# A change to a kernel

A Trainium2 kernel in raw Bass. Each change is traced through the code before it is run; then its result is given, and at the end why.

## The inputs

From the reference program:

~~~python
kernel_name = 'mk_prb_d1_jaxref_r8_fab4a4'
_drawn_inputs = setup_inputs
def setup_inputs(seed: int=0):
    np.random.seed(seed)
    _w = jnp.asarray
    def _L0_attn_setup():
        import jax, jax.numpy as jnp
        import numpy as np
        EPS = 1e-08
        GROUPS = 128
        def log_g(x):
            return jnp.where(x >= 0, jnp.log(jax.nn.relu(x) + 0.5 + EPS), -jax.nn.softplus(-x) + EPS)
        def grouped_linear(x, W):
            B, S, D = x.shape
            G = W.shape[0]
            xg = x.reshape(B, S, G, D // G)
            y = jnp.einsum('bsgi,goi->bsgo', xg, W)
            return y.reshape(B, S, -1)
        def parallel_scan_log(log_coeffs, log_values):
            a_star = jnp.cumsum(log_coeffs + EPS, axis=1)
            log_h0_plus_b_star = jax.lax.cumlogsumexp(log_values - a_star, axis=1)
            return jnp.exp(a_star + log_h0_plus_b_star)
        key = jax.random.key(seed)
        k_x, k_f, k_i, k_h = jax.random.split(key, 4)
        B, S, D, H = (4, 1024, 128, 128)
        din_g, dout_g = (D // GROUPS, H // GROUPS)
        fan_in = din_g
        bound = 1.0 / np.sqrt(fan_in)
        x_t = jax.random.normal(k_x, (B, S, D), dtype=jnp.float32)
        Wf = jax.random.uniform(k_f, (GROUPS, dout_g, din_g), jnp.float32, -bound, bound)
        Wi = jax.random.uniform(k_i, (GROUPS, dout_g, din_g), jnp.float32, -bound, bound)
        Wh = jax.random.uniform(k_h, (GROUPS, dout_g, din_g), jnp.float32, -bound, bound)
        return {'x_t': x_t, 'Wf': Wf, 'Wi': Wi, 'Wh': Wh}
    _L0_attn_in = _L0_attn_setup()
    def _L0_ffn_setup():
        import jax, jax.numpy as jnp
        import numpy as np
        TOP_K = 2
        key = jax.random.key(seed)
        ks = jax.random.split(key, 5)
        B, T, D, F, E = (4, 256, 128, 512, 8)
        s = 0.02
        return {'x': jax.random.normal(ks[0], (B, T, D), jnp.float32), 'gate_w': jax.random.normal(ks[1], (D, E), jnp.float32) * s, 'w1': jax.random.normal(ks[2], (E, D, F), jnp.float32) * s, 'w3': jax.random.normal(ks[3], (E, D, F), jnp.float32) * s, 'w2': jax.random.normal(ks[4], (E, F, D), jnp.float32) * s}
    _L0_ffn_in = _L0_ffn_setup()
    _d = {'L0_attn_x_t': _L0_attn_in['x_t'], 'L0_attn_Wf': _L0_attn_in['Wf'], 'L0_attn_Wi': _L0_attn_in['Wi'], 'L0_attn_Wh': _L0_attn_in['Wh'], 'L0_ffn_gate_w': _L0_ffn_in['gate_w'], 'L0_ffn_w1': _L0_ffn_in['w1'], 'L0_ffn_w3': _L0_ffn_in['w3'], 'L0_ffn_w2': _L0_ffn_in['w2']}
    _x0 = _d['L0_attn_x_t']
    _d['L0_attn_x_t'] = jax.random.normal(jax.random.fold_in(jax.random.key(seed), 1), (8, 256, 128), dtype=_x0.dtype)
    del _x0
    return _d
def setup_inputs(seed=0):
    import zlib
    import numpy as np
    out = dict(_drawn_inputs(seed))
    spreads = {}
    factors = {'L0_ffn_gate_w': 8.0,
     'L0_ffn_w1': 8.0,
     'L0_ffn_w3': 8.0,
     'L0_ffn_w2': 8.0,
     'L0_attn_Wf': 6.197,
     'L0_attn_Wi': 5.353}
    for name, (base, spread) in spreads.items():
        noise = np.random.default_rng([zlib.crc32(name.encode()), seed]).standard_normal(out[name].shape)
        drawn = base * np.exp(spread * noise) if base else spread * noise
        out[name] = jnp.asarray(drawn.astype(out[name].dtype))
    for name, factor in factors.items():
        out[name] = (out[name] * factor).astype(out[name].dtype)
    return out
~~~

## The kernel

This version passes the check below. Parts that the changes do not touch are left out, as marked.

~~~python
from contextlib import ExitStack
import concourse.bass as bass
from concourse import mybir
ALU = mybir.AluOpType
ACT = mybir.ActivationFunctionType
AX = mybir.AxisListType
F32 = mybir.dt.float32
F16 = mybir.dt.float16
BF16 = mybir.dt.bfloat16
I32 = mybir.dt.int32
F32R = mybir.dt.float32r
P = 128
TOP_K = 2
LN_EPS = 1e-5
EPS = 1e-8
# ... lines 16 to 21 stand in the diff
    B, S, D = x.shape
    E, _, F = w1.shape
    T = B * S
    NT = T // P
    FC = F // P
# ... lines 27 to 36 stand in the diff
            return ctx.enter_context(nc.sbuf_tensor(name, shape, dt))
# ... lines 38 to 47 stand in the diff
        ident = sb("ident", [P, P])
        before = sb("before", [P, P], BF16)
        ones = sb("ones", [P, P], BF16)
        expert_worth = sb("expert_worth", [P, E])
        block_edge = sb("block_edge", [P, NT])
        block_no = sb("block_no", [P, NB])
        slot_no = sb("slot_no", [P, P], F16)
        token_no1 = sb("token_no1", [P, NT])
# ... lines 56 to 62 stand in the diff
        root = sb("root", [P, NT])
        newton = sb("newton", [P, NT])
        rstd = sb("rstd", [P, NT])
        logits = sb("logits", [P, TOP_K, NT, E])
        hits = sb("hits", [P, NT, E])
        worth = sb("worth", [P, NT, E])
        best_worth = sb("best_worth", [P, NT])
        is_choice = sb("is_choice", [P, TOP_K, NT, E])
# ... lines 71 to 77 stand in the diff
        count = sb("count", [P, E])
        over_edge = sb("over_edge", [P, E, NT])
# ... lines 80 to 85 left out
        slot = sb("slot", [P, NSET])
        slot_i = sb("slot_i", [P, NSET], I32)
# ... lines 88 to 96 stand in the diff
        index = sb("index", [P, NB, 2], I32)
        passed = sb("passed", [1, NB, E])
# ... lines 99 to 123 stand in the diff
        consts_zero = sem("consts_zero")
        consts_ready = sem("consts_ready")
        minus_ready = sem("minus_ready")
        stats_ready = sem("stats_ready")
        moments_ready = sem("moments_ready")
        var_ready = sem("var_ready")
# ... lines 130 to 135 stand in the diff
        logits_ready = sem("logits_ready")
        routing_step = sem("routing_step")
        chosen_ready = sem("chosen_ready")
        counts_ready = sem("counts_ready")
        slot_ready = sem("slot_ready")
# ... lines 141 to 146 stand in the diff
        index_ready = sem("index_ready")
        expert_ready = sem("expert_ready")
        hi_ready = sem("hi_ready")
        lo_ready = sem("lo_ready")
        capped = sem("capped")
        exp_ready = sem("exp_ready")
        ln_ready = sem("ln_ready")
        hid_ready = sem("hid_ready")
        softplus_ready = sem("softplus_ready")
        diff_ready = sem("diff_ready")
        update_ready = sem("update_ready")
# ... lines 158 to 161 left out
        gathered = [sem(f"gathered{j}") for j in range(LOOP)]
        xgT_ps_ready = sem("xgT_ps_ready")
        xg_hi_ready = sem("xg_hi_ready")
        xg_lo_ready = sem("xg_lo_ready")
        gate_done = sem("gate_done")
        up_done = sem("up_done")
        silu_ready = sem("silu_ready")
        hb_ready = sem("hb_ready")
# ... lines 170 to 172 left out
        y_ps_ready = sem("y_ps_ready")
        yb_ready = sem("yb_ready")
        scattered = [sem(f"scattered{j}") for j in range(LOOP)]
        y_back = [sem(f"y_back{q}") for q in range(4)]
        first_added = sem("first_added")
        out_ready = sem("out_ready")
        out_stored = sem("out_stored")
# ... lines 180 to 185 stand in the diff
            return c if g is None else g * LOOP + c
        def need(eng, what, g, c):
            if g is not None:
                eng.wait_ge(what, g * LOOP + (c + 1))
            elif c >= 0:
                eng.wait_ge(what, c + 1)
        def landed(eng, what, g, c):
            turns = c // LOOP + 1
            if g is not None:
                eng.wait_ge(what[c % LOOP], g * 16 + 16 * turns)
            elif c >= 0:
                eng.wait_ge(what[c % LOOP], 16 * turns)
        def run_blocks(eng, body, lead):
            for b in range(lead):
                body(None, b)
            with eng.Fori(0, B) as g:
                for c in range(lead, lead + LOOP):
                    body(g, c)
            for b in range(lead + B * LOOP, NB):
                body(None, b)
        @block.sync
        def _(sp):
            for q in range(4):
                sp.dma_start(xs[:, q * QT:(q + 1) * QT, :], x_rows[:, q * QT:(q + 1) * QT, :]).then_inc(x_in[q], 16)
            sp.dma_start(gate_sb[:, :], gate_w).then_inc(cols_in, 16)
            for n, src in enumerate((Wf, Wi, Wh)):
# ... lines 212 to 218 stand in the diff
                else:
# ... lines 220 to 225 stand in the diff
            for q in range(4):
                for k in range(TOP_K):
                    rows = slice(k * T + q * QT * P, k * T + (q + 1) * QT * P)
                    sp.dma_start(y_back_at[k][:, q * QT:(q + 1) * QT, :],
                                 y_rows[rows, :].rearrange("(t p) d -> p t d", p=P)).then_inc(y_back[q], 16)
            for q in range(4):
                sp.wait_ge(out_ready, q + 1)
                sp.dma_start(out_rows[:, q * QT:(q + 1) * QT, :], base[:, q * QT:(q + 1) * QT, :]
                             ).then_inc(out_stored, 16)
            sp.wait_ge(out_stored, 64)
        @block.gpsimd
        def _(pool):
            nc.gpsimd.memset(ident[:, :], 0.0).then_inc(consts_zero, 1)
            nc.gpsimd.memset(before[:, :], 1.0).then_inc(consts_zero, 1)
            nc.gpsimd.memset(keep_going[:, :, :], 1.0).then_inc(consts_zero, 1)
            nc.gpsimd.memset(ones[:, :], 1.0).then_inc(consts_ready, 1)
            pool.wait_ge(consts_zero, 3)
            nc.gpsimd.affine_select(out=ident[:, :], in_=ident[:, :], compare_op=ALU.not_equal, fill=1.0,
                                    base=0, pattern=[[-1, P]], channel_multiplier=1).then_inc(consts_ready, 1)
            nc.gpsimd.affine_select(out=before[:, :], in_=before[:, :], compare_op=ALU.is_gt, fill=0.0,
                                    base=0, pattern=[[1, P]], channel_multiplier=-1).then_inc(consts_ready, 1)
            nc.gpsimd.memset(keep_going[:, :, 0:1], 0.0).then_inc(consts_ready, 1)
            for tile, pattern, start, per_partition in (
                    (expert_worth[:, :], [[-1, E]], E, 0), (block_edge[:, :], [[P, NT]], 0, 0),
                    (block_no[:, :], [[1, NB]], 0, 0), (slot_no[:, :], [[1, P]], 0, 0),
                    (token_no1[:, :], [[P, NT]], 1, 1), (dump_row[:, :], [[P, NB]], TOP_K * T + 1, 1)):
                nc.gpsimd.iota(tile, pattern, base=start, channel_multiplier=per_partition,
# ... lines 253 to 272 stand in the diff
                need(pool, xgT_ps_ready, None, b - LOOP)
                nc.gpsimd.indirect_dma_start(
                    xg[:, j, :], None, xn_rows, bass.IndirectOffsetOnAxis(ap=index[:, b, 0:1], axis=0)
                ).then_inc(gathered[j], 16)
            def scatter(b):
                need(pool, yb_ready, None, b)
                nc.gpsimd.indirect_dma_start(
                    y_rows, bass.IndirectOffsetOnAxis(ap=index[:, b, 1:2], axis=0), yb[:, b % LOOP, :], None
                ).then_inc(scattered[b % LOOP], 16)
            pool.wait_ge(index_ready, 1)
            pool.wait_ge(xn_stored, 16)
            for b in range(LOOP):
                gather(b)
            pool.wait_ge(index_ready, 2)
            for b in range(NB):
                if b + LOOP < NB:
                    gather(b + LOOP)
                if b >= 2:
                    scatter(b - 2)
            scatter(NB - 2)
            scatter(NB - 1)
        @block.scalar
        def _(act):
# ... lines 296 to 333 stand in the diff
                nc.scalar.activation(xg_hi[:, c % 2, :], xgT_ps, ACT.Copy).then_inc(xg_hi_ready, 1)
            def gate(g, c):
                need(act, gate_done, g, c)
                need(act, hb_ready, g, c - 2)
                nc.scalar.activation(silu[:, c % 2, :], gate_ps[c % 2][:, :], ACT.Silu).then_inc(silu_ready, 1)
            def hT_high(g, c):
# ... lines 340 to 363 stand in the diff
                for t in range(h * HT, (h + 1) * HT):
                    if t % QT == 0:
                        dve.wait_ge(x_in[t // QT], 16)
                    nc.vector.bn_stats(stats[:, t, :], xs[:, t, :]).then_inc(stats_ready, 1)
            def moments_of(h):
                for t in range(h * HT, (h + 1) * HT):
                    dve.wait_ge(stats_ready, t + 1)
                    nc.vector.bn_aggr(moments[:, t, :], stats[:, t, :]).then_inc(moments_ready, 1)
                dve.wait_ge(moments_ready, (h + 1) * HT)
                nc.vector.tensor_scalar(var[:, h * HT:(h + 1) * HT], moments[:, h * HT:(h + 1) * HT, 1], LN_EPS,
                                        None, ALU.add).then_inc(var_ready, 1)
            def normalised(h):
                at = slice(h * HT, (h + 1) * HT)
                dve.wait_ge(root_ready, h + 1)
                nc.vector.reciprocal(rstd[:, at], root[:, at]).then_inc(rstd_step, 1)
                dve.wait_ge(rstd_step, 4 * h + 1)
                nc.vector.tensor_tensor(newton[:, at], rstd[:, at], rstd[:, at], ALU.mult).then_inc(rstd_step, 1)
                dve.wait_ge(rstd_step, 4 * h + 2)
                nc.vector.scalar_tensor_tensor(out=newton[:, at], in0=var[:, at], scalar=-0.5, in1=newton[:, at],
                                               op0=ALU.mult, op1=ALU.mult).then_inc(rstd_step, 1)
                dve.wait_ge(rstd_step, 4 * h + 3)
# ... lines 385 to 392 stand in the diff
            moments_of(0)
            stats_of(1)
# ... lines 395 to 400 stand in the diff
            dve.wait_ge(logits_ready, 4)
            nc.vector.tensor_copy(flat(logits[:, 0, :, :]), logits_ps).then_inc(routing_step, 1)
            dve.wait_ge(routing_step, 1)
            for k in range(TOP_K):
                nc.vector.tensor_reduce(top_logit[:, k, :], logits[:, k, :, :], AX.X, ALU.max
                                        ).then_inc(routing_step, 1)
                dve.wait_ge(routing_step, 6 * k + 2)
                nc.vector.tensor_tensor(hits[:, :, :], logits[:, k, :, :], bcast(top_logit[:, k, :], [[1, NT], [0, E]]),
                                        ALU.is_equal).then_inc(routing_step, 1)
                dve.wait_ge(routing_step, 6 * k + 3)
                nc.vector.tensor_tensor(worth[:, :, :], hits[:, :, :], bcast(expert_worth[:, :], [[0, NT], [1, E]]),
                                        ALU.mult).then_inc(routing_step, 1)
                dve.wait_ge(routing_step, 6 * k + 4)
                nc.vector.tensor_reduce(best_worth[:, :], worth[:, :, :], AX.X, ALU.max).then_inc(routing_step, 1)
                dve.wait_ge(routing_step, 6 * k + 5)
                nc.vector.tensor_tensor(is_choice[:, k, :, :], worth[:, :, :],
                                        bcast(best_worth[:, :], [[1, NT], [0, E]]), ALU.is_equal
                                        ).then_inc(routing_step, 1)
                dve.wait_ge(routing_step, 6 * k + 6)
                if k == 0:
                    nc.vector.scalar_tensor_tensor(out=flat(logits[:, 1, :, :]), in0=flat(is_choice[:, 0, :, :]),
                                                   scalar=MASKED, in1=flat(logits[:, 0, :, :]), op0=ALU.mult,
                                                   op1=ALU.add).then_inc(routing_step, 1)
                    dve.wait_ge(routing_step, 7)
# ... lines 425 to 430 stand in the diff
            dve.wait_ge(routing_step, 13)
            nc.vector.tensor_tensor(over_edge[:, :, :], bcast(count[:, :], [[1, E], [0, NT]]),
                                    bcast(block_edge[:, :], [[0, E], [1, NT]]), ALU.is_gt).then_inc(routing_step, 1)
            dve.wait_ge(routing_step, 15)
            nc.vector.tensor_reduce(blocks[:, :], over_edge[:, :, :], AX.X, ALU.add).then_inc(routing_step, 1)
            dve.wait_ge(routing_step, 16)
            nc.vector.tensor_tensor_scan(blocks_end[:, :], ones[:, 0:E], blocks[:, :], 0.0, ALU.mult, ALU.add).then_inc(routing_step, 1)
            dve.wait_ge(routing_step, 17)
            nc.vector.tensor_tensor(first_block[:, :], blocks_end[:, :], blocks[:, :], ALU.subtract).then_inc(routing_step, 1)
            dve.wait_ge(routing_step, 18)
            nc.vector.tensor_scalar(run_add[:, :, 0], first_block[:, :], float(P), None, ALU.mult).then_inc(routing_step, 1)
# ... lines 442 to 447 left out
            nc.vector.tensor_tensor(slot_of[:, :, :], earlier_ps.rearrange("p (t e) -> p t e", e=E),
                                    tile_base[:, :, :].rearrange("p e t -> p t e"), ALU.add).then_inc(routing_step, 1)
            dve.wait_ge(routing_step, 21)
            nc.vector.tensor_tensor(picked[:, :, :, :].rearrange("p k t e -> p k (t e)"),
                                    is_choice[:, :, :, :].rearrange("p k t e -> p k (t e)"),
                                    bcast(slot_of[:, :, :], [[0, TOP_K], [1, NT * E]]), ALU.mult).then_inc(routing_step, 1)
            dve.wait_ge(routing_step, 22)
            nc.vector.tensor_reduce(slot[:, :].rearrange("p (k t) -> p k t", k=TOP_K), picked[:, :, :, :],
                                    AX.X, ALU.add).then_inc(routing_step, 1)
# ... lines 457 to 459 left out
            nc.vector.tensor_scalar(slot_row_i[:, :], slot_i[:, :], P - 1, None, ALU.bitwise_and).then_inc(slot_ready, 1)
# ... lines 461 to 473 stand in the diff
                                        ).then_inc(in_row_ready, 1)
            nc.vector.tensor_tensor(passed[:, :, :], bcast(block_no[0:1, :], [[1, NB], [0, E]]),
                                    bcast(first_block[0:1, :], [[0, NB], [1, E]]), ALU.is_ge).then_inc(routing_step, 1)
            dve.wait_ge(routing_step, 26)
# ... lines 478 to 487 stand in the diff
            nc.vector.scalar_tensor_tensor(out=empty[:, :], in0=any1[:, :], scalar=0.0, in1=dump_row[:, :],
                                           op0=ALU.is_equal, op1=ALU.mult).then_inc(routing_step, 1)
            nc.vector.scalar_tensor_tensor(out=dest_a[:, :], in0=any1[:, :], scalar=-1.0, in1=second[:, :],
# ... lines 491 to 509 stand in the diff
                nc.vector.tensor_tensor(xg_lo[:, c % 2, :], xgT_ps, xg_hi[:, c % 2, :].bitcast(F32), ALU.subtract
                                        ).then_inc(xg_lo_ready, 1)
            def gated(g, c):
# ... lines 513 to 541 stand in the diff
                tiles = bass.ds(r * (S // P), S // P)
                nc.vector.tensor_tensor(base[:, tiles, :], h_ps.rearrange("p (t d) -> p t d", d=D), xs[:, tiles, :],
# ... lines 544 to 549 stand in the diff
                if g is not None and c % LOOP == 2:
                    scanned(g)
                if g is not None and c % LOOP == 0:
                    added(g)
# ... lines 554 to 590 stand in the diff
            logits_of(3)
            pe.wait_ge(chosen_ready, 1)
            picks = chosen[:, :, :].rearrange("p t e -> p (t e)")
            nc.tensor.matmul(earlier_ps, before[:, :], picks, start=True, stop=True)
            nc.tensor.matmul(total_ps, ones[:, :], picks, start=True, stop=True).then_inc(counts_ready, 1)
            pe.wait_ge(in_block_ready, 1)
            for k in range(TOP_K):
                for t in range(NT):
                    pe.wait_ge(in_row_ready, k * NT + t + 1)
# ... lines 600 to 625 stand in the diff
                for f in range(FC):
# ... lines 627 to 641 stand in the diff
                for t in range(S // P):
# ... lines 643 to 665 stand in the diff
    import numpy as _np
# ... lines 667 to 682 left out
~~~

## The check

Each version is built for the chip and then run in the instruction-level simulator with its race detector on. The run must end, and the outputs must be finite and agree with the reference within bounds. A version can fail by a data race, a semaphore race, a deadlock, NaN or inf, wrong values, a read of memory that it has not written, or a refusal by the build. The simulator fills memory that was never written with NaN and refuses most reads of bytes that still belong to an earlier tile.

## Change 1, to the kernel above

~~~diff
--- before.py
+++ after.py
@@ -16,6 +16,8 @@
 LOOP = 4
 GATE_CAP = 40.0
 MASKED = -3.0e38
+WARM_START = 110
+WARM_BLOCKS = 30
 def bcast(ap, pattern, offset=0):
     return bass.AP(ap.tensor, ap.offset + offset, [list(ap.ap[0])] + pattern)
 def mixed_layer(nc, x, Wf, Wi, Wh, gate_w, w1, w3, w2, out):
@@ -27,10 +29,10 @@
     NSET = TOP_K * NT
     NB = T * TOP_K // P + E - 1
     assert D == P and T <= 2 ** 11 and 2 * LOOP < NB and S == 2 * P
-    HALF = NT // 2
+    ROW = D + TOP_K
     x_rows = x.rearrange("b (h p) d -> p (b h) d", p=P)
     out_rows = out.rearrange("b (h p) d -> p (b h) d", p=P)
-    xn_rows = nc.dram_tensor("xn_rows", [T, D], F32).ap()
+    xn_rows = nc.dram_tensor("xn_rows", [T, ROW], F32).ap()
     y_rows = nc.dram_tensor("y_rows", [(TOP_K * NT + NB) * P, D], F32).ap()
     with ExitStack() as ctx:
         def sb(name, shape, dt=F32):
@@ -38,10 +40,9 @@
         def sem(name):
             return ctx.enter_context(nc.semaphore(name))
         W1, W3, W2 = 0, 1, 2
-        HALVES = 2
-        raw = sb("raw", [P, 3, E * F])
-        hi = sb("hi", [P, 3 * E * F], F32R)
-        lo = sb("lo", [P, 3 * E * F], F32R)
+        HI, LO = 0, 1
+        split = sb("split", [P, 2, 3 * E * F], F32R)
+        raw = split[:, LO, :].bitcast(F32)
         gate_sb = sb("gate_sb", [P, E])
         gru_cols = sb("gru_cols", [P, 3])
         minus_cols = sb("minus_cols", [P, 3])
@@ -56,7 +57,7 @@
         dump_row = sb("dump_row", [P, NB])
         keep_going = sb("keep_going", [P, E, NT])
         xs = sb("xs", [P, NT, D])
-        xn = sb("xn", [P, NT, D])
+        xn = sb("xn", [P, NT, ROW])
         stats = sb("stats", [P, NT, 6])
         moments = sb("moments", [P, NT, 2])
         var = sb("var", [P, NT])
@@ -71,7 +72,6 @@
         chosen = sb("chosen", [P, NT, E], BF16)
         top_logit = sb("top_logit", [P, TOP_K, NT])
         picked = sb("picked", [P, TOP_K, NT, E])
-        share = sb("share", [P, TOP_K, NT])
         gap = sb("gap", [P, NT])
         gap_exp = sb("gap_exp", [P, NT])
         gap_sum = sb("gap_sum", [P, NT])
@@ -88,9 +88,11 @@
         slot_block = sb("slot_block", [P, NSET], I32)
         slot_row_i = sb("slot_row_i", [P, NSET], I32)
         slot_row = sb("slot_row", [P, NSET])
+        in_row = sb("in_row", [P, NSET, P], F16)
         in_block = sb("in_block", [P, NSET, NB], F16)
         inv1 = sb("inv1", [P, TOP_K, NB])
         second = sb("second", [P, NB])
+        is_first = sb("is_first", [P, NB])
         any1 = sb("any1", [P, NB])
         empty = sb("empty", [P, NB])
         dest_a = sb("dest_a", [P, NB])
@@ -99,25 +101,27 @@
         expert_f = sb("expert_f", [1, NB])
         expert_at = sb("expert_at", [1, NB], I32)
         xnT = sb("xnT", [P, T])
-        f_part = xn[:, :, :].rearrange("p t d -> p (t d)")
-        base = xn
+        f_part = sb("f_part", [P, T])
+        base = xn[:, :, 0:D]
         i_part = sb("i_part", [P, T])
-        hid = raw[:, W1, 0:T]
-        relu_seq, keep_seq, value_seq, h_seq = (raw[:, W3, n * S:(n + 1) * S] for n in range(4))
-        xg = sb("xg", [P, LOOP, D])
+        hid = sb("hid", [P, T])
+        relu_seq, keep_seq, value_seq, h_seq = (sb(f"{what}_seq", [P, S]) for what in ("relu", "keep", "value", "h"))
+        xg = sb("xg", [P, LOOP, ROW])
         xg_hi = sb("xg_hi", [P, 2, P], F32R)
         xg_lo = sb("xg_lo", [P, 2, P], F32R)
-        silu, hb = (raw[:, W1, T + n * 2 * F:T + (n + 1) * 2 * F].rearrange("p (j f) -> p j f", j=2) for n in range(2))
+        silu = sb("silu", [P, 2, F])
+        hb = sb("hb", [P, 2, F])
         hT_hi = sb("hT_hi", [P, 2, F], F32R)
         hT_lo = sb("hT_lo", [P, 2, F], F32R)
+        slot_share = sb("slot_share", [P, 2])
         yb = sb("yb", [P, LOOP, D])
-        in_row = raw[:, W1, T:2 * T].bitcast(F16).rearrange("p (s r) -> p s r", r=P)
-        y_back_at = [raw[:, W2, k * T:(k + 1) * T].rearrange("p (t d) -> p t d", d=D) for k in range(TOP_K)]
+        y_back_at = [raw[:, k * T:(k + 1) * T].rearrange("p (t d) -> p t d", d=D) for k in range(TOP_K)]
         bank = [ctx.enter_context(nc.psum_tensor(f"bank{n}", [P, 512], F32)) for n in range(8)]
         gate_ps, up_ps, hT_ps = bank[0:2], bank[2:4], bank[4]
-        xgT_ps, y_ps, h_ps = bank[5][:, 0:P], bank[6][:, 0:P], bank[7][:, 0:S]
+        xgT_ps, y_ps, h_ps = bank[5][:, 0:P], bank[6][:, 0:2 * P], bank[7][:, 0:S]
         logits_ps, earlier_ps, total_ps = (bank[n][:, 0:NT * E] for n in (4, 5, 6))
         inverse_ps = bank[7][:, 0:TOP_K * NB]
+        idle_ps = bank[7][:, 2 * P:3 * P]
         x_in = [sem(f"x_in{q}") for q in range(4)]
         cols_in = sem("cols_in")
         raw_in = [sem(f"raw_in{n}") for n in range(6)]
@@ -130,6 +134,7 @@
         root_ready = sem("root_ready")
         rstd_step = sem("rstd_step")
         xn_ready = sem("xn_ready")
+        xn_rest_ready = sem("xn_rest_ready")
         xn_stored = sem("xn_stored")
         xnT_ps_ready = sem("xnT_ps_ready")
         xnT_ready = sem("xnT_ready")
@@ -141,6 +146,7 @@
         gap_ready = sem("gap_ready")
         gap_exp_ready = sem("gap_exp_ready")
         share_step = sem("share_step")
+        slot_share_ready = sem("slot_share_ready")
         in_row_ready = sem("in_row_ready")
         in_block_ready = sem("in_block_ready")
         inverse_ready = sem("inverse_ready")
@@ -180,6 +186,7 @@
         block = ctx.enter_context(nc.Block())
         QT = NT // 4
         HT = NT // 2
+        OWN = HT - 3
         RAW = 4 * F
         NCONST = 10
         def number(g, c):
@@ -212,7 +219,7 @@
                 sp.dma_start(gru_cols[:, n:n + 1], src.rearrange("g o i -> g (o i)")).then_inc(cols_in, 16)
             for n in range(6):
                 experts = slice(n % 2 * 4, n % 2 * 4 + 4)
-                dst = raw[:, n // 2, n % 2 * RAW:(n % 2 + 1) * RAW]
+                dst = raw[:, n * RAW:(n + 1) * RAW]
                 if n // 2 == W2:
                     sp.dma_start(dst.rearrange("p (e c d) -> p e c d", e=4, c=FC),
                                  w2[experts].rearrange("e (c p) d -> p e c d", p=P)).then_inc(raw_in[n], 16)
@@ -220,6 +227,8 @@
                     sp.dma_start(dst.rearrange("p (e f) -> p e f", e=4),
                                  (w1, w3)[n // 2][experts].rearrange("e p f -> p e f")).then_inc(raw_in[n], 16)
             sp.wait_ge(xn_ready, 2)
+            sp.wait_ge(xn_rest_ready, 2)
+            sp.wait_ge(share_step, 3)
             sp.dma_start(xn_rows.rearrange("(t p) d -> p t d", p=P), xn[:, :, :]).then_inc(xn_stored, 16)
             for b in range(NB - LOOP, NB):
                 landed(sp, scattered, None, b)
@@ -253,20 +262,18 @@
                                allow_small_or_imprecise_dtypes=True).then_inc(consts_ready, 1)
             pool.wait_ge(cols_in, 64)
             nc.gpsimd.tensor_scalar(minus_cols[:, :], gru_cols[:, :], -1.0, None, ALU.mult).then_inc(minus_ready, 1)
-            pool.wait_ge(xnT_ready, 4)
-            pool.wait_ge(minus_ready, 1)
-            pool.wait_ge(xn_stored, 16)
-            for n, part in enumerate((f_part, i_part[:, :])):
-                nc.gpsimd.tensor_scalar(part, xnT[:, :], minus_cols[:, n:n + 1], GATE_CAP, ALU.mult,
-                                        ALU.min).then_inc(capped, 1)
+            for h in range(2):
+                pool.wait_ge(rstd_step, 4 * h + 4)
+                for t in range(h * HT + OWN, (h + 1) * HT):
+                    last = nc.gpsimd.tensor_scalar(xn[:, t, 0:D], xs[:, t, :], moments[:, t, 0:1], rstd[:, t:t + 1],
+                                                   ALU.subtract, ALU.mult)
+                last.then_inc(xn_rest_ready, 1)
             def low_part(n):
                 pool.wait_ge(hi_ready, n + 1)
                 at = slice(n * RAW, (n + 1) * RAW)
-                nc.gpsimd.tensor_tensor(lo[:, at], raw[:, n // 2, n % 2 * RAW:(n % 2 + 1) * RAW],
-                                        hi[:, at].bitcast(F32), ALU.subtract).then_inc(lo_ready, 1)
-            low_part(0)
-            low_part(1)
-            for n in range(2, 6):
+                nc.gpsimd.tensor_tensor(split[:, LO, at], raw[:, n * RAW:(n + 1) * RAW],
+                                        split[:, HI, at].bitcast(F32), ALU.subtract).then_inc(lo_ready, 1)
+            for n in range(6):
                 low_part(n)
             def gather(b):
                 j = b % LOOP
@@ -296,38 +303,40 @@
             nc.scalar.preload_act_table(ACT.Sqrt)
             def high_part(n):
                 act.wait_ge(raw_in[n], 16)
-                nc.scalar.activation(hi[:, n * RAW:(n + 1) * RAW], raw[:, n // 2, n % 2 * RAW:(n % 2 + 1) * RAW],
+                nc.scalar.activation(split[:, HI, n * RAW:(n + 1) * RAW], raw[:, n * RAW:(n + 1) * RAW],
                                      ACT.Copy).then_inc(hi_ready, 1)
             def turned(q):
                 act.wait_ge(xnT_ps_ready, q + 1)
                 nc.scalar.activation(xnT[:, q * QT * P:(q + 1) * QT * P], bank[q][:, :], ACT.Copy
                                      ).then_inc(xnT_ready, 1)
-            for h in range(2):
+            def std_of(h):
                 act.wait_ge(var_ready, h + 1)
                 nc.scalar.activation(root[:, h * HT:(h + 1) * HT], var[:, h * HT:(h + 1) * HT], ACT.Sqrt
                                      ).then_inc(root_ready, 1)
+            std_of(0)
+            std_of(1)
             nc.scalar.preload_act_table_set("natural_log_exp_and_others")
-            for q in range(4):
-                turned(q)
+            turned(0)
+            turned(1)
             high_part(0)
-            high_part(1)
-            act.wait_ge(capped, 1)
-            nc.scalar.activation(f_part, f_part, ACT.Exp).then_inc(exp_ready, 1)
-            act.wait_ge(capped, 2)
-            nc.scalar.activation(i_part[:, :], i_part[:, :], ACT.Exp).then_inc(exp_ready, 1)
-            act.wait_ge(exp_ready, 1)
-            nc.scalar.activation(f_part, f_part, ACT.Ln, bias=1.0).then_inc(ln_ready, 1)
-            act.wait_ge(exp_ready, 2)
-            nc.scalar.activation(i_part[:, :], i_part[:, :], ACT.Ln, bias=1.0).then_inc(ln_ready, 1)
+            turned(2)
+            turned(3)
+            for n in range(1, 4):
+                high_part(n)
             act.wait_ge(gap_ready, 1)
             nc.scalar.activation(gap_exp[:, :], gap[:, :], ACT.Exp).then_inc(gap_exp_ready, 1)
-            for n in range(2, 6):
-                high_part(n)
+            high_part(4)
+            high_part(5)
+            act.wait_ge(capped, 8)
+            for part in (f_part[:, :], i_part[:, :]):
+                nc.scalar.activation(part, part, ACT.Exp).then_inc(exp_ready, 1)
+            for n, part in enumerate((f_part[:, :], i_part[:, :])):
+                act.wait_ge(exp_ready, n + 1)
+                nc.scalar.activation(part, part, ACT.Ln, bias=1.0).then_inc(ln_ready, 1)
             act.wait_ge(xnT_ready, 4)
-            act.wait_ge(lo_ready, 1)
-            nc.scalar.activation(hid, xnT[:, :], ACT.Sigmoid, scale=gru_cols[:, 2:3]).then_inc(hid_ready, 1)
+            nc.scalar.activation(hid[:, :], xnT[:, :], ACT.Sigmoid, scale=gru_cols[:, 2:3]).then_inc(hid_ready, 1)
             act.wait_ge(diff_ready, 1)
-            nc.scalar.activation(i_part[:, :], f_part, ACT.Sigmoid).then_inc(update_ready, 1)
+            nc.scalar.activation(i_part[:, :], f_part[:, :], ACT.Sigmoid).then_inc(update_ready, 1)
             def xg_high(g, c):
                 need(act, xgT_ps_ready, g, c)
                 need(act, up_done, g, c - 2)
@@ -340,24 +349,16 @@
                 need(act, hT_ps_ready, g, c)
                 need(act, y_ps_ready, g, c - 2)
                 nc.scalar.activation(hT_hi[:, c % 2, :], hT_ps[:, :], ACT.Copy).then_inc(hT_hi_ready, 1)
-            def result(g, c):
-                need(act, y_ps_ready, g, c)
-                landed(act, scattered, g, c - LOOP)
-                nc.scalar.activation(yb[:, c % LOOP, :], y_ps, ACT.Copy).then_inc(yb_ready, 1)
             def act_block(g, c):
                 if g is not None or c < NB - 1:
                     xg_high(g, c + 1)
                 gate(g, c)
                 if g is not None or c > 0:
                     hT_high(g, c - 1)
-                if g is not None or c > 1:
-                    result(g, c - 2)
             nc.scalar.preload_act_table(ACT.Silu)
             xg_high(None, 0)
-            run_blocks(act, act_block, LOOP + 2)
+            run_blocks(act, act_block, LOOP + 1)
             hT_high(None, NB - 1)
-            result(None, NB - 2)
-            result(None, NB - 1)
         @block.vector
         def _(dve):
             def stats_of(h):
@@ -385,8 +386,8 @@
                 nc.vector.scalar_tensor_tensor(out=rstd[:, at], in0=newton[:, at], scalar=1.5, in1=rstd[:, at],
                                                op0=ALU.add, op1=ALU.mult).then_inc(rstd_step, 1)
                 dve.wait_ge(rstd_step, 4 * h + 4)
-                for t in range(h * HT, (h + 1) * HT):
-                    last = nc.vector.tensor_scalar(xn[:, t, :], xs[:, t, :], moments[:, t, 0:1], rstd[:, t:t + 1],
+                for t in range(h * HT, h * HT + OWN):
+                    last = nc.vector.tensor_scalar(xn[:, t, 0:D], xs[:, t, :], moments[:, t, 0:1], rstd[:, t:t + 1],
                                                    ALU.subtract, ALU.mult)
                 last.then_inc(xn_ready, 1)
             stats_of(0)
@@ -395,6 +396,15 @@
             normalised(0)
             moments_of(1)
             normalised(1)
+            def capped_gates(q):
+                dve.wait_ge(xnT_ready, q + 1)
+                at = slice(q * QT * P, (q + 1) * QT * P)
+                for n, part in enumerate((f_part, i_part)):
+                    nc.vector.tensor_scalar(part[:, at], xnT[:, at], minus_cols[:, n:n + 1], GATE_CAP, ALU.mult,
+                                            ALU.min).then_inc(capped, 1)
+            dve.wait_ge(minus_ready, 1)
+            for q in range(3):
+                capped_gates(q)
             def flat(tile):
                 return tile.rearrange("p t e -> p (t e)")
             dve.wait_ge(consts_ready, NCONST)
@@ -425,6 +435,7 @@
             nc.vector.tensor_tensor(chosen[:, :, :], is_choice[:, 0, :, :], is_choice[:, 1, :, :], ALU.add
                                     ).then_inc(chosen_ready, 1)
             nc.vector.tensor_tensor(gap[:, :], top_logit[:, 1, :], top_logit[:, 0, :], ALU.subtract).then_inc(gap_ready, 1)
+            capped_gates(3)
             dve.wait_ge(counts_ready, 1)
             nc.vector.tensor_reduce(count[:, :], total_ps.rearrange("p (t e) -> p e t", e=E), AX.X, ALU.add).then_inc(routing_step, 1)
             nc.vector.tensor_copy(run_add[:, :, 1:NT], total_ps.rearrange("p (t e) -> p e t", e=E)[:, :, 0:NT - 1]).then_inc(routing_step, 1)
@@ -461,13 +472,18 @@
             nc.vector.tensor_scalar(slot_block[:, :], slot_i[:, :], 7, None, ALU.logical_shift_right).then_inc(slot_ready, 1)
             dve.wait_ge(slot_ready, 2)
             nc.vector.tensor_copy(slot_row[:, :], slot_row_i[:, :]).then_inc(slot_ready, 1)
+            dve.wait_ge(gap_exp_ready, 1)
+            nc.vector.tensor_scalar(gap_sum[:, :], gap_exp[:, :], 1.0, None, ALU.add).then_inc(share_step, 1)
+            dve.wait_ge(share_step, 1)
+            nc.vector.reciprocal(xn[:, :, D], gap_sum[:, :]).then_inc(share_step, 1)
+            dve.wait_ge(share_step, 2)
+            nc.vector.tensor_tensor(xn[:, :, D + 1], xn[:, :, D], gap_exp[:, :], ALU.mult).then_inc(share_step, 1)
             nc.vector.tensor_tensor(in_block[:, :, :], bcast(slot_block[:, :], [[1, NSET], [0, NB]]),
                                     bcast(block_no[:, :], [[0, NSET], [1, NB]]), ALU.is_equal).then_inc(routing_step, 1)
             dve.wait_ge(routing_step, 25)
             nc.vector.tensor_tensor(in_block[:, :, :].rearrange("p (k t) b -> p k t b", k=TOP_K),
                                     in_block[:, :, :].rearrange("p (k t) b -> p k t b", k=TOP_K),
                                     bcast(token_no1[:, :], [[0, TOP_K], [1, NT], [0, NB]]), ALU.mult).then_inc(in_block_ready, 1)
-            dve.wait_ge(lo_ready, 2)
             dve.wait_ge(slot_ready, 3)
             for n in range(NSET):
                 nc.vector.tensor_scalar(in_row[:, n, :], slot_no[:, :], slot_row[:, n:n + 1], None, ALU.is_equal
@@ -478,10 +494,16 @@
             nc.vector.tensor_reduce(expert_f[:, :], passed[:, :, :], AX.X, ALU.add).then_inc(routing_step, 1)
             dve.wait_ge(routing_step, 27)
             nc.vector.tensor_scalar(expert_at[:, :], expert_f[:, :], float(F), -float(F), ALU.mult, ALU.add).then_inc(expert_ready, 1)
+            def softplus(n, part):
+                dve.wait_ge(ln_ready, n + 1)
+                nc.vector.scalar_tensor_tensor(out=part, in0=xnT[:, :], scalar=minus_cols[:, n:n + 1],
+                                               in1=part, op0=ALU.mult, op1=ALU.max).then_inc(softplus_ready, 1)
+            softplus(0, f_part[:, :])
             dve.wait_ge(inverse_ready, 1)
             nc.vector.tensor_copy(inv1[:, :, :].rearrange("p k b -> p (k b)"), inverse_ps).then_inc(routing_step, 1)
             dve.wait_ge(routing_step, 28)
             nc.vector.tensor_tensor(any1[:, :], inv1[:, 0, :], inv1[:, 1, :], ALU.add).then_inc(routing_step, 1)
+            nc.vector.tensor_scalar(is_first[:, :], inv1[:, 1, :], 0.0, None, ALU.is_equal)
             nc.vector.tensor_scalar(second[:, :], inv1[:, 1, :], 0.0, float(T), ALU.is_gt, ALU.mult).then_inc(routing_step, 1)
             dve.wait_ge(routing_step, 30)
             nc.vector.tensor_scalar(index[:, :, 0], any1[:, :], -1.0, 0.0, ALU.add, ALU.max).then_inc(index_ready, 1)
@@ -491,19 +513,16 @@
                                            op0=ALU.add, op1=ALU.add).then_inc(routing_step, 1)
             dve.wait_ge(routing_step, 32)
             nc.vector.tensor_tensor(index[:, :, 1], dest_a[:, :], empty[:, :], ALU.add).then_inc(index_ready, 1)
-            dve.wait_ge(minus_ready, 1)
-            for n, part in enumerate((f_part, i_part[:, :])):
-                dve.wait_ge(ln_ready, n + 1)
-                nc.vector.scalar_tensor_tensor(out=part, in0=xnT[:, :], scalar=minus_cols[:, n:n + 1],
-                                               in1=part, op0=ALU.mult, op1=ALU.max).then_inc(softplus_ready, 1)
+            softplus(1, i_part[:, :])
             dve.wait_ge(softplus_ready, 2)
-            nc.vector.tensor_tensor(f_part, f_part, i_part[:, :], ALU.subtract).then_inc(diff_ready, 1)
-            dve.wait_ge(gap_exp_ready, 1)
-            nc.vector.tensor_scalar(gap_sum[:, :], gap_exp[:, :], 1.0, None, ALU.add).then_inc(share_step, 1)
-            dve.wait_ge(share_step, 1)
-            nc.vector.reciprocal(share[:, 0, :], gap_sum[:, :]).then_inc(share_step, 1)
-            dve.wait_ge(share_step, 2)
-            nc.vector.tensor_tensor(share[:, 1, :], share[:, 0, :], gap_exp[:, :], ALU.mult).then_inc(share_step, 1)
+            nc.vector.tensor_tensor(f_part[:, :], f_part[:, :], i_part[:, :], ALU.subtract).then_inc(diff_ready, 1)
+            def share_of(g, c):
+                landed(dve, gathered, g, c)
+                need(dve, hb_ready, g, c - 2)
+                nc.vector.scalar_tensor_tensor(out=slot_share[:, c % 2:c % 2 + 1], in0=xg[:, c % LOOP, D:D + 1],
+                                               scalar=is_first[:, bass.ds(number(g, c), 1)],
+                                               in1=xg[:, c % LOOP, D + 1:D + 2], op0=ALU.mult, op1=ALU.max
+                                               ).then_inc(slot_share_ready, 1)
             def xg_low(g, c):
                 need(dve, xg_hi_ready, g, c)
                 need(dve, up_done, g, c - 2)
@@ -513,29 +532,36 @@
                 need(dve, up_done, g, c)
                 need(dve, silu_ready, g, c)
                 need(dve, hT_ps_ready, g, c - 2)
-                nc.vector.tensor_tensor(hb[:, c % 2, :], silu[:, c % 2, :], up_ps[c % 2][:, :], ALU.mult
-                                        ).then_inc(hb_ready, 1)
+                need(dve, slot_share_ready, g, c)
+                nc.vector.scalar_tensor_tensor(out=hb[:, c % 2, :], in0=silu[:, c % 2, :],
+                                               scalar=slot_share[:, c % 2:c % 2 + 1], in1=up_ps[c % 2][:, :],
+                                               op0=ALU.mult, op1=ALU.mult).then_inc(hb_ready, 1)
             def hT_low(g, c):
                 need(dve, hT_hi_ready, g, c)
                 need(dve, y_ps_ready, g, c - 2)
                 nc.vector.tensor_tensor(hT_lo[:, c % 2, :], hT_ps[:, :], hT_hi[:, c % 2, :].bitcast(F32), ALU.subtract
                                         ).then_inc(hT_lo_ready, 1)
+            def result(g, c):
+                need(dve, y_ps_ready, g, c)
+                landed(dve, scattered, g, c - LOOP)
+                nc.vector.tensor_reduce(yb[:, c % LOOP, :], y_ps.rearrange("p (n d) -> p d n", n=2), AX.X, ALU.add
+                                        ).then_inc(yb_ready, 1)
             def gated_update(r):
                 seq = bass.ds(r * S, S)
-                nc.vector.tensor_scalar(relu_seq, xnT[:, seq], gru_cols[:, 2:3], 0.0, ALU.mult, ALU.max
+                nc.vector.tensor_scalar(relu_seq[:, :], xnT[:, seq], gru_cols[:, 2:3], 0.0, ALU.mult, ALU.max
                                         ).then_inc(seq_step, 1)
-                nc.vector.tensor_scalar(keep_seq, i_part[:, seq], -1.0 - EPS, 1.0 + EPS, ALU.mult, ALU.add
+                nc.vector.tensor_scalar(keep_seq[:, :], i_part[:, seq], -1.0 - EPS, 1.0 + EPS, ALU.mult, ALU.add
                                         ).then_inc(seq_step, 1)
                 dve.wait_ge(seq_step, r * 4 + 2)
-                nc.vector.scalar_tensor_tensor(out=value_seq, in0=hid[:, seq], scalar=0.5 + EPS, in1=relu_seq,
+                nc.vector.scalar_tensor_tensor(out=value_seq[:, :], in0=hid[:, seq], scalar=0.5 + EPS, in1=relu_seq[:, :],
                                                op0=ALU.min, op1=ALU.add).then_inc(seq_step, 1)
             def scanned(r):
                 seq = bass.ds(r * S, S)
                 dve.wait_ge(seq_step, r * 4 + 3)
-                nc.vector.tensor_tensor(value_seq, value_seq, i_part[:, seq], ALU.mult
+                nc.vector.tensor_tensor(value_seq[:, :], value_seq[:, :], i_part[:, seq], ALU.mult
                                         ).then_inc(seq_step, 1)
                 dve.wait_ge(seq_step, r * 4 + 4)
-                nc.vector.tensor_tensor_scan(h_seq, keep_seq, value_seq, 0.0, ALU.mult, ALU.add
+                nc.vector.tensor_tensor_scan(h_seq[:, :], keep_seq[:, :], value_seq[:, :], 0.0, ALU.mult, ALU.add
                                              ).then_inc(h_seq_ready, 1)
             def added(r):
                 dve.wait_ge(h_ps_ready, r + 1)
@@ -544,6 +570,7 @@
                                         ALU.add).then_inc(base_ready, 1)
             def dve_block(g, c):
                 if g is not None or c < NB - 1:
+                    share_of(g, c + 1)
                     xg_low(g, c + 1)
                 if g is not None and c % LOOP == 1:
                     gated_update(g)
@@ -554,37 +581,44 @@
                 gated(g, c)
                 if g is not None or c > 0:
                     hT_low(g, c - 1)
+                if g is not None or c > 1:
+                    result(g, c - 2)
             dve.wait_ge(hid_ready, 1)
             dve.wait_ge(update_ready, 1)
+            share_of(None, 0)
             xg_low(None, 0)
-            run_blocks(dve, dve_block, LOOP + 1)
+            run_blocks(dve, dve_block, LOOP + 2)
             hT_low(None, NB - 1)
-            dve.wait_ge(share_step, 3)
+            result(None, NB - 2)
+            result(None, NB - 1)
             dve.wait_ge(base_ready, B)
             for q in range(4):
+                tiles = slice(q * QT, (q + 1) * QT)
                 dve.wait_ge(y_back[q], 32)
-                for k in range(TOP_K):
-                    if k == 1:
-                        dve.wait_ge(first_added, q + 1)
-                    for t in range(q * QT, (q + 1) * QT):
-                        last = nc.vector.scalar_tensor_tensor(out=base[:, t, :], in0=y_back_at[k][:, t, :],
-                                                              scalar=share[:, k, t:t + 1], in1=base[:, t, :],
-                                                              op0=ALU.mult, op1=ALU.add)
-                    last.then_inc(first_added if k == 0 else out_ready, 1)
+                nc.vector.tensor_tensor(base[:, tiles, :], base[:, tiles, :], y_back_at[0][:, tiles, :], ALU.add
+                                        ).then_inc(first_added, 1)
+                dve.wait_ge(first_added, q + 1)
+                nc.vector.tensor_tensor(base[:, tiles, :], base[:, tiles, :], y_back_at[1][:, tiles, :], ALU.add
+                                        ).then_inc(out_ready, 1)
         @block.tensor
         def _(pe):
             pe.wait_ge(consts_ready, NCONST)
             pe.wait_ge(cols_in, 64)
+            def stay_warm(count):
+                for _ in range(count):
+                    nc.tensor.matmul(idle_ps, ones[:, :], before[:, :], start=True, stop=True)
             def logits_of(q):
                 pe.wait_ge(xnT_ready, q + 1)
                 for t in range(q * QT, (q + 1) * QT):
                     last = nc.tensor.matmul(logits_ps[:, t * E:(t + 1) * E], xnT[:, t * P:(t + 1) * P], gate_sb[:, :],
                                             start=True, stop=True)
                 last.then_inc(logits_ready, 1)
+            stay_warm(WARM_START)
             for q in range(4):
                 pe.wait_ge(xn_ready, q // 2 + 1)
+                pe.wait_ge(xn_rest_ready, q // 2 + 1)
                 for t in range(q * QT, (q + 1) * QT):
-                    last = nc.tensor.transpose(bank[q][:, (t % QT) * P:(t % QT + 1) * P], xn[:, t, :], ident[:, :])
+                    last = nc.tensor.transpose(bank[q][:, (t % QT) * P:(t % QT + 1) * P], xn[:, t, 0:D], ident[:, :])
                 last.then_inc(xnT_ps_ready, 1)
                 if q > 0:
                     logits_of(q - 1)
@@ -600,26 +634,26 @@
                     last = nc.tensor.matmul(inverse_ps[:, k * NB:(k + 1) * NB], in_row[:, k * NT + t, :],
                                             in_block[:, k * NT + t, :], start=(t == 0), stop=(t == NT - 1))
             last.then_inc(inverse_ready, 1)
+            stay_warm(WARM_BLOCKS)
             def weights_of(g, c):
                 return pe.value_load(expert_at[0:1, bass.ds(number(g, c), 1)], min_val=0, max_val=(E - 1) * F)
-            def product(out_ps, x_hi, x_lo, at, width, start, stop):
-                nc.tensor.matmul(out_ps, x_hi, hi[:, bass.ds(at, width)], start=start, stop=False)
-                nc.tensor.matmul(out_ps, x_hi, lo[:, bass.ds(at, width)], start=False, stop=False)
-                return nc.tensor.matmul(out_ps, x_lo, hi[:, bass.ds(at, width)], start=False, stop=stop)
+            def weights(part, at, width):
+                return split[:, part, bass.ds(at, width)]
+            def product(out_ps, j, at):
+                nc.tensor.matmul(out_ps, xg_hi[:, j, :], weights(HI, at, F), start=True, stop=False)
+                nc.tensor.matmul(out_ps, xg_hi[:, j, :], weights(LO, at, F), start=False, stop=False)
+                return nc.tensor.matmul(out_ps, xg_lo[:, j, :], weights(HI, at, F), start=False, stop=True)
             def turn_x(g, c):
                 landed(pe, gathered, g, c)
                 need(pe, xg_lo_ready, g, c - 1)
-                nc.tensor.transpose(xgT_ps, xg[:, c % LOOP, :], ident[:, :]).then_inc(xgT_ps_ready, 1)
-            def up(g, c):
+                nc.tensor.transpose(xgT_ps, xg[:, c % LOOP, 0:D], ident[:, :]).then_inc(xgT_ps_ready, 1)
+            def up(g, c, at):
                 j = c % 2
-                at = weights_of(g, c)
                 need(pe, xg_lo_ready, g, c)
                 need(pe, silu_ready, g, c - 2)
                 need(pe, hb_ready, g, c - 2)
-                product(gate_ps[j][:, :], xg_hi[:, j, :], xg_lo[:, j, :], at + W1 * E * F, F, True, True
-                        ).then_inc(gate_done, 1)
-                product(up_ps[j][:, :], xg_hi[:, j, :], xg_lo[:, j, :], at + W3 * E * F, F, True, True
-                        ).then_inc(up_done, 1)
+                product(gate_ps[j][:, :], j, at + W1 * E * F).then_inc(gate_done, 1)
+                product(up_ps[j][:, :], j, at + W3 * E * F).then_inc(up_done, 1)
             def turn_h(g, c):
                 need(pe, hb_ready, g, c)
                 need(pe, hT_lo_ready, g, c - 1)
@@ -627,15 +661,17 @@
                     last = nc.tensor.transpose(hT_ps[:, f * P:(f + 1) * P], hb[:, c % 2, f * P:(f + 1) * P],
                                                ident[:, :])
                 last.then_inc(hT_ps_ready, 1)
-            def down(g, c):
+            def down(g, c, at):
                 j = c % 2
-                at = weights_of(g, c)
                 need(pe, hT_lo_ready, g, c)
                 need(pe, yb_ready, g, c - 1)
                 for f in range(FC):
                     rows = slice(f * P, (f + 1) * P)
-                    last = product(y_ps, hT_hi[:, j, rows], hT_lo[:, j, rows], at + (W2 * E * F + f * D), D,
-                                   f == 0, f == FC - 1)
+                    w_at = at + (W2 * E * F + f * D)
+                    nc.tensor.matmul(y_ps.rearrange("p (n d) -> p n d", n=2), hT_hi[:, j, rows],
+                                     split[:, :, bass.ds(w_at, D)], start=(f == 0), stop=False)
+                    last = nc.tensor.matmul(y_ps[:, P:2 * P], hT_lo[:, j, rows], weights(HI, w_at, D),
+                                            start=False, stop=(f == FC - 1))
                 last.then_inc(y_ps_ready, 1)
             def turn_seq(r):
                 pe.wait_ge(h_seq_ready, r + 1)
@@ -643,23 +679,28 @@
                     last = nc.tensor.transpose(h_ps[:, t * P:(t + 1) * P], h_seq[:, t * P:(t + 1) * P], ident[:, :])
                 last.then_inc(h_ps_ready, 1)
             def pe_block(g, c):
+                if g is not None or c > 1:
+                    turn_h(g, c - 2)
+                if g is not None or c > 2:
+                    down_at = weights_of(g, c - 3)
+                up_at = weights_of(g, c)
+                if g is not None or c > 2:
+                    down(g, c - 3, down_at)
                 if g is not None or c < NB - 1:
                     turn_x(g, c + 1)
-                up(g, c)
+                up(g, c, up_at)
                 if g is not None and c % LOOP == 3:
                     turn_seq(g)
-                if g is not None or c > 0:
-                    turn_h(g, c - 1)
-                if g is not None or c > 1:
-                    down(g, c - 2)
             pe.wait_ge(expert_ready, 1)
             pe.wait_ge(index_ready, 1)
             pe.wait_ge(lo_ready, 6)
             turn_x(None, 0)
             run_blocks(pe, pe_block, LOOP)
+            turn_h(None, NB - 2)
+            down(None, NB - 3, weights_of(None, NB - 3))
             turn_h(None, NB - 1)
-            down(None, NB - 2)
-            down(None, NB - 1)
+            down(None, NB - 2, weights_of(None, NB - 2))
+            down(None, NB - 1, weights_of(None, NB - 1))
 _INS = ['L0_attn_x_t', 'L0_attn_Wf', 'L0_attn_Wi', 'L0_attn_Wh', 'L0_ffn_gate_w', 'L0_ffn_w1', 'L0_ffn_w3', 'L0_ffn_w2']
 _OUTS = [((8, 256, 128), 'float32')]
 def kernel(**inputs):
~~~

### Trace

1. The diff, in order.
- Constants: `WARM_START = 110`, `WARM_BLOCKS = 30`.
- `ROW = D + TOP_K` = 130: `xn`, `xn_rows` and `xg` rows widen by two share columns.
- `raw`, `hi`, `lo` become `split` [P, 2, 12288] F32R, with `raw` a view of its LO half.
- `share` goes. `in_row`, `is_first`, `f_part`, `hid`, the four sequence tiles, `silu`, `hb` and `slot_share` become tiles of their own.
- `y_back_at` moves to raw columns 0 to 4095. `y_ps` widens to 256 columns of bank 6. `idle_ps` is bank 7, columns 256 to 383.
- New semaphores: `xn_rest_ready`, `slot_share_ready`.
- SP: two more waits before the store of `xn`.
- Pool: three tiles per half are normalised there, the capping leaves, and `low_part` works in place.
- ACT: reordered; `result` leaves.
- DVE: capping, shares, `is_first`, `share_of`, a scaled `hb`, `result` as a reduce, and a shorter tail.
- PE: `stay_warm` twice, a joined `down`, and a block order that is one stage later.

2. Space. `raw`, `hi` and `lo` took 3 × 49152 = 147456 bytes per partition; `split` takes 98304. New tiles: `f_part` 8192, `hid` 8192, sequences 4096, `silu` and `hb` 8192, `in_row` 8192, the wider rows about 160, so about 37 KB against 49152 freed. This closes.

3. Normalisation. With NT = 16, HT = 8 and OWN = 5, DVE writes tiles 0 to 4 and 8 to 12, Pool 5 to 7 and 13 to 15. Pool waits `rstd_step` 4 and then 8, which follow `moments` and `rstd`. All its operands are in SBUF. PE and SP wait for both `xn_ready` and `xn_rest_ready`. The share columns are written by DVE before `share_step` 3, on which SP waits. All 130 columns are therefore written before the store.

4. Is a split half read before it is ready? `high_part(n)` waits `raw_in[n]`, `low_part(n)` waits `hi_ready` n+1, and PE waits `lo_ready` 6. The in-place subtraction reads and writes the same element positions. `y_back_at` reuses LO columns 0 to 4095 after SP has waited for the last four scatters, which follow `yb_ready` and so PE's last products. Closed.

5. Do the early waits form a cycle? `gap_ready` comes from DVE before `capped_gates(3)`, and ACT's `gap_exp` needs only DMA loads and `xnT` before it. `capped` reaches 2 × 4 = 8 without anything from ACT later than `xnT_ready` 4. `ln_ready` 1 then frees `softplus(0)`. `diff_ready` and `update_ready` follow in order. No cycle.

6. Is `is_first` ordered without an increment? It follows `any1`, which raises `routing_step` to 29, and `second` follows it with 30. DVE then executes `dve.wait_ge(routing_step, 30)`. The Trainium skill states that the VectorE queue is strict FIFO, and a held instruction waits for earlier ones; `second`, the next instruction in that FIFO, completes before the wait passes. The reader `share_of` comes many waits later. No failure is drawn from this.

7. Block pipeline at c = 5. PE runs `turn_h(3)`, `down(2)`, `turn_x(6)`, `up(5)`. DVE runs `share_of(6)`, `xg_low(6)`, `gated(5)`, `hT_low(4)`, `result(3)`. `gated(5)` needs `hT_ps_ready` of 3, issued before `up(5)`. `hT_low(4)` needs `turn_h(4)`, the first item of PE block 6, which needs `hb` 4 and `hT_lo` 3, both earlier. `result(3)` needs `down(3)` in PE block 6, which needs `yb` 2 from DVE block 4. At the end PE runs `turn_h(NB - 2)`, `down(NB - 3)`, `turn_h(NB - 1)` and the last two downs, matching DVE's tail. No deadlock.

8. `down`: the first matmul writes 256 columns of bank 6 and clears its bits at f = 0. The second adds x_lo·hi to columns 128 to 255. The reduce adds the halves: hi·hi + hi·lo + lo·hi. Columns 0 to 127 never get `stop=True`, but `last_mm` has no effect on the chip by the PSUM page. Values hold.

9. `stay_warm(WARM_START)` writes bank 7 before anything else uses it. It waits for `consts_ready` 10, so `ones` and `before` are written. Closed.

10. Does `stay_warm(WARM_BLOCKS)` meet a reader of bank 7? `inverse_ps = bank[7][:, 0:TOP_K * NB]` is columns 0 to 45, since NB = 2048·2/128 + 7 = 39 gives TOP_K·NB = 78; the range is corrected to columns 0 to 77. `last.then_inc(inverse_ready, 1)` comes first, and then 30 matmuls write `idle_ps` in the same bank, on all 128 partitions, with no wait between them. DVE does `dve.wait_ge(inverse_ready, 1)` and copies `inverse_ps` to `inv1`. PE's next wait, `expert_ready`, stands after those 30 matmuls, and it would not cover the copy anyway. Nothing orders the copy against the writes. Columns differ, but the Trainium skill's PSUM page says a TensorE write and a VectorE read in one bank and quadrant at once collide at disjoint columns too. `softplus(0)` may delay the copy by chance, but supplies no order. This is a bank conflict.

11. `xg` has a new reader. `share_of` on DVE reads `xg[:, c % LOOP, D:D + 1]`, yet `gather(b)` still waits only `need(pool, xgT_ps_ready, None, b - LOOP)`. Trip b = 0 in Pool's loop: `gather(4)` overwrites slot 0 once `xgT_ps_ready` is 1 and `index_ready` is 2. `turn_x(0)` needs `expert_ready`, `index_ready` 1, `lo_ready` 6 and `gathered[0]`, none of which follows `share_of(0)`. DVE reaches `share_of(0)` only after `softplus(1)`, `diff_ready`, `hid_ready` and `update_ready`, all after `index_ready` 2. No scatter has been issued yet, so no `yb_ready` wait orders the two. The DMA write and the DVE read of slot 0 are unordered, and block 4's share may be read for block 0.

12. Trip b = 1: `gather(5)` needs `turn_x(1)`, hence `xg_lo` 0, which follows `share_of(0)` but not `share_of(1)`. Unordered again. Trip b = 3: `scatter(0)` came before, waiting `yb_ready` 1 from DVE block 2, after `share_of(3)`; that closes, and later trips likewise. Only the first three reuses are exposed.

13. Remaining: `slot_share[c % 2]` is rewritten after `hb_ready` of c - 2, which closes. `base` aliases `xn`, written after a gather that followed `xn_stored`; this closes.

14. Ranking. The bank 7 overlap is met first; the unordered refill of `xg` slots 0 to 2 follows and holds even if the detector compares bytes only. Both are accesses nothing orders. The forecast is a data race; wrong shares would be its consequence.

Verdict before the run: it fails with a data race (chance of passing: 4 in 100).

### Result

The version failed with a data race.

~~~text
PsumBankConflict: PSUM bank conflict (core 0): DVE READ(bank7) and the earlier PE WRITE(bank7) both use PSUM bank 7, partitions 0-31, and nothing orders them: the earlier instruction is PE instruction #202 and engine DVE is only synchronized with PE instructions through #176.
Prior Instruction I-1356 :  PE Matmult out=[dt.float32@bank7_set+256:[[512, 128], [1, 128]]] in=[dt.bfloat16@before_set:[[128, 128], [1, 128]], dt.bfloat16@ones_set:[[128, 128], [1, 128]]] start_tensor_calc=True stop_tensor_calc=True tile_size=(128, 128) tile_position=(0, 0) 
Current Instruction I-807 : DVE TensorCopy wait:S[inverse_ready]>=1 out=[dt.float32@inv1_set:[[78, 128], [1, 78]]] in=[dt.float32@bank7_set:[[512, 128], [1, 78]]]  update:S[routing_step]++1
~~~

## Trying a fix

Step 10 found this: I-1356, PE #202, is a `WARM_BLOCKS` matmul at `bank7_set+256`, and I-807 is the `inv1` copy, ordered only through #176. `bank[3]` is free at both warm-ups. Step 11's `xg` refill and a misplaced sequence phase are mended too.

~~~diff
--- before.py
+++ after.py
@@ -122,5 +122,5 @@
         logits_ps, earlier_ps, total_ps = (bank[n][:, 0:NT * E] for n in (4, 5, 6))
         inverse_ps = bank[7][:, 0:TOP_K * NB]
-        idle_ps = bank[7][:, 2 * P:3 * P]
+        idle_ps = bank[3][:, 0:P]
         x_in = [sem(f"x_in{q}") for q in range(4)]
         cols_in = sem("cols_in")
@@ -279,4 +279,5 @@
                 j = b % LOOP
                 need(pool, xgT_ps_ready, None, b - LOOP)
+                need(pool, slot_share_ready, None, b - LOOP)
                 nc.gpsimd.indirect_dma_start(
                     xg[:, j, :], None, xn_rows, bass.IndirectOffsetOnAxis(ap=index[:, b, 0:1], axis=0)
@@ -573,9 +574,9 @@
                     share_of(g, c + 1)
                     xg_low(g, c + 1)
+                if g is not None and c % LOOP == 2:
+                    gated_update(g)
+                if g is not None and c % LOOP == 3:
+                    scanned(g)
                 if g is not None and c % LOOP == 1:
-                    gated_update(g)
-                if g is not None and c % LOOP == 2:
-                    scanned(g)
-                if g is not None and c % LOOP == 0:
                     added(g)
                 gated(g, c)
~~~

PE waits `xnT_ready` 4 before the second warm-up, so ACT has left `bank[3]`. `slot_share_ready` orders each refill after `share_of`. With DVE's lead at `LOOP + 2`, c runs 6 to 9; `scanned(0)` at 6 would await `seq_step` 3 from `gated_update(0)` at 9. The shifted phases run at 6, 7 and 9, and `turn_seq(0)` in PE block 7 still finds its producer. The unstopped half of `y_ps` remains a small risk. Chance of passing: 82 in 100.

The patched version passed the check.

The run confirms that the check finds no conflict on `bank[3]` and that the program ends; it was not run on a chip. The patch cures the fault and keeps both warm-ups. The `xg` wait and the shifted phases were not run alone, so the runs do not show that either was needed. For trips from b = 3 on, that wait repeats order which step 12 already found. The scan now starts one block later than the first residues meant.

## Why change 1 failed

The deciding rule is on the Trainium skill's PSUM page: two engines on one bank and quadrant need order whatever the columns. It measures a TensorE write against a VectorE read at disjoint columns as raising the error, with mostly wrong data read, so a chip that overlaps them is harmed too.

Before the change PE's next write to bank 7 was `turn_seq`, whose `h_seq_ready` wait follows the `inv1` copy in DVE's order.

A second fault, read from the code and not run alone, breaks another rule: an engine must not wait for an increment that it issues only later itself. Before the change DVE's lead of `LOOP + 1` gave c = 5 to 8, so `gated_update(g)` preceded `scanned(g)` in a trip; a lead of `LOOP + 2` with the same residues reverses them.

The trace in hindsight. Step 10 decided it. The result settles that `softplus(0)` did not order the copy.

False: step 10's first "columns 0 to 45", which it corrected itself to 0 to 77 (2 × 39 = 78 columns). Step 8 also names the wrong operand: the second matmul of `down` takes `hT_lo`, not x_lo.

False too: step 7's "No deadlock", which left out the recurrence. DVE's trip runs c = 6, 7, 8, 9, and `scanned(0)` comes before `gated_update(0)` in it. Step 14's ranking lacks this deadlock; the failing run stopped before it, so it is read from the code.

The race of steps 11 and 12 on `xg` slots 0 to 2 stands in the printed code. The failing run stopped at another pair, so no message shows it; the patched version adds the wait `slot_share_ready` for it.

To carry over. When idle matmuls are added to keep TensorE busy, check that no read or write by another engine in the PSUM bank and 32-partition quadrants they write is still unordered with them, since disjoint columns of one bank give no protection.
